# A change to a kernel

A Trainium2 kernel in raw Bass. Each change is traced through the code before it is run; then its result is given, and at the end why.

## The inputs

From the reference program:

~~~python
kernel_name = 'mk_macaron_d1_jaxref_r8_c6a4de'
~~~

The reference program's inputs, by name, type and shape:

~~~text
L0_attn_x: float32 [8, 1024, 128]
L0_attn_Wq: float32 [128, 128]
L0_attn_Wk: float32 [128, 128]
L0_attn_Wv: float32 [128, 128]
L0_attn_Wo: float32 [128, 128]
L0_attn_bo: float32 [128]
L0_ffn_Wg: float32 [8, 128, 512]
L0_ffn_Wu: float32 [8, 128, 512]
L0_ffn_Wd: float32 [8, 512, 128]
~~~

## The kernel

This version passes the check below. Parts that the changes do not touch are left out, as marked.

~~~python
from collections import defaultdict
from contextlib import ExitStack
import concourse.bass as bass
from concourse import mybir
P = 128
F32 = mybir.dt.float32
F16 = mybir.dt.float16
BF16 = mybir.dt.bfloat16
I32 = mybir.dt.int32
ALU = mybir.AluOpType
ACT = mybir.ActivationFunctionType
AX = mybir.AxisListType
LN_EPS = 1e-5
ATT_EPS = 1e-5
HEADS = 16
W_EXP = 4
MIN_EXP = 40
H_EXP = 2 * (7 + W_EXP + 1) - 15
EXP_MASK = 0x7F800000
# ... lines 20 to 25 left out
SPARE = 680
def macaron_program(nc, x_d, wq_d, wk_d, wv_d, wo_d, bo_d, wg_d, wu_d, wd_d, out_d):
    B, L, E = x_d.shape
    X, _, FF = wg_d.shape
    D = E // HEADS
    T = 512
    TT = T // P
    BB = L // T
    NB = B * BB
    SL = FF // P
    NC = X * SL
    NP = 4
# ... lines 38 to 52 stand in the diff
    seg_of = {fb: s for s, fb in enumerate(segs)}
    NS = len(segs)
    NU = NS * NC
# ... lines 56 to 66 left out
    pe_at, act_at, dve_at, pool_at, sp_at = (defaultdict(list) for _ in range(5))
    load, pair, held = defaultdict(int), {}, {}
# ... lines 69 to 78 left out
    def vector(t, kind, i, n, two=False):
        while True:
            share = room(t, n)
            if share and not (two and any(pair.get(u) == "pool" for u in share)):
                break
            t += 1
        for u, part in share.items():
            load[u] += part
            if two:
                pair[u] = "dve"
        dve_at[t].append((kind, i))
        end = max(share)
        return end + (SPARE - load[end] < 192)
# ... lines 92 to 97 left out
    def take(t, kind, i, then=None):
        while t in held or t + 1 in held or (then and room(t + 1, T + 64) is None):
            t += 1
        held[t] = held[t + 1] = (kind, i)
# ... lines 102 to 125 left out
    load.update({t: -(T + 64) for t in range(NF)})
    def first_use(x):
        return units.index((0, SL * x))
    for x in range(X):
# ... lines 130 to 136 stand in the diff
                else:
                    pool_at[t].append(("w" + w + "_lo", x))
# ... lines 139 to 155 stand in the diff
            for e in range(2, 2 * NZ - 1):
                results(ends_at[e] + LAG + 1, e)
        elif s > 1:
# ... lines 159 to 163 left out
            t = take(NU + LAG + 1, "out_T", s + 2 * NZ - 2, "resid")
        if f == 2:
            sp_at[t].append(("out", s + 2 * NZ - 2))
# ... lines 167 to 174 stand in the diff
        t = vector(t + 4 + i, "watt_lo", i, 256) - 3 - i
    sp_at[t + 7].append(("watt_turn", 0))
    def att_head(b, at):
# ... lines 178 to 211 left out
        for half in range(2):
# ... lines 213 to 215 left out
        for half in range(2):
# ... lines 217 to 268 left out
    down_in, made = defaultdict(list), 0
    for t in range(LAG, LAST):
        while made < min(NU, t - LAG + 1 - owed[t]) and not (t == made + LAG and made in starts):
            down_in[t].append(made)
            made += 1
# ... lines 274 to 281 stand in the diff
    with ExitStack() as ctx:
        def sb(name, shape, dt=F32):
            return ctx.enter_context(nc.sbuf_tensor(name, shape, dt))
        wg_hi, wg_lo = sb("wg_hi", [P, NC * P], F16), sb("wg_lo", [P, NC * P], F16)
        wu_hi, wu_lo = sb("wu_hi", [P, NC * P], F16), sb("wu_lo", [P, NC * P], F16)
        wd_hi, wd_lo = sb("wd_hi", [P, NC * P], F16), sb("wd_lo", [P, NC * P], F16)
        x_tok = sb("x_tok", [P, NB * TT, E])
# ... lines 289 to 293 left out
        raw_g, raw_u, raw_d = (arena[:, i * n_raw:(i + 1) * n_raw] for i in range(3))
# ... lines 295 to 314 left out
        xn_hi, xn_lo, xa_hi, xa_lo = xn[:, :, 0, :], xn[:, :, 1, :], xa[:, :, 0, :], xa[:, :, 1, :]
        xn_tok = sb("xn_tok", [P, 2, T])
        half_tok = sb("half_tok", [P, 4, 2, T], F16)
        stats = sb("stats", [P, 4, TT, 6])
        mean_var = sb("mean_var", [P, 4, TT, 2])
        var_eps, rstd = sb("var_eps", [P, 4, TT]), sb("rstd", [P, 4, TT])
# ... lines 321 to 327 stand in the diff
        den_all = sb("den_all", [P, HEADS * L // P])
        warm = sb("warm", [P, TT])
        scal = sb("scal", [P, 96])
        amax_part = sb("amax_part", [P, 3, 2])
        def col(i):
            return scal[:, i:i + 1]
        def cells(j, k, m=1):
            return scal[:, 13 * j + k:13 * j + k + m]
        amax_row, amax_all, pow2, scale, unscale = ([cells(j, k) for k in range(13)] for j in range(5))
        G, U, DN, Q, K, V, O = (0, 3, 6), (1, 4, 7), (2, 5, 8), 9, 10, 11, 12
# ... lines 338 to 345 left out
        psum = [ctx.enter_context(nc.psum_tensor(f"bank{i}", [P, T], F32)) for i in range(8)]
        NG, NUP = 3, 3
        gate_ps, up_ps, down_ps, misc_ps = psum[0:3], psum[3:6], psum[6], psum[7]
# ... lines 349 to 353 left out
        def sem(name):
            if name not in sems:
                sems[name] = ctx.enter_context(nc.semaphore(name))
            return sems[name]
        x_rows = x_d.rearrange("b l e -> (b l) e")
        out_rows = out_d.rearrange("b l e -> (b l) e")
        def block_rows(rows, blk):
            return rows[blk * T:(blk + 1) * T, :].rearrange("(t p) e -> p t e", p=P)
        def x_block(blk):
            return x_tok[:, blk * TT:(blk + 1) * TT, :]
        def x_flat(blk):
            return x_block(blk).rearrange("p t e -> p (t e)")
# ... lines 366 to 377 stand in the diff
        @block.sync
        def _(sp):
            def load_x(blk):
                sp.dma_start(x_block(blk), block_rows(x_rows, blk)).then_inc(sem(f"x_in{blk}"), 16)
            def turn_out(kind, i, to):
                sp.wait_ge(sem("turn"), evac[kind, i])
# ... lines 384 to 388 left out
            def load_w(w, i):
                pair = slice(i * X // NP, (i + 1) * X // NP)
                if w < 2:
                    sp.dma_start(piece(w, i).rearrange("p (x f) -> p x f", f=FF),
                                 (wg_d, wu_d)[w][pair, :, :].rearrange("x e f -> e x f")).then_inc(sem(f"w{w}_in{i}"), 16)
                else:
                    sp.dma_start(piece(w, i).rearrange("p (c e) -> p c e", e=E),
# ... lines 396 to 403 stand in the diff
            for i, src in enumerate((wq_d, wk_d, wv_d, wo_d)):
                sp.dma_start(watt_raw[i][:, :], src).then_inc(sem(f"watt_in{i}"), 16)
            sp.dma_start(bo_col, bo_d.rearrange("(e a) -> e a", a=1)).then_inc(sem("bo_in"), 16)
            for blk in range(2, NB):
                load_x(blk)
            for n in range(FIRST, LAST):
                for kind, i in sp_at[n]:
                    if kind == "T":
                        sp.wait_ge(sem("lo"), i - 1)
                        if i >= NX:
                            sp.wait_ge(sem("up"), seg_end[i - NX])
# ... lines 415 to 417 left out
                    elif kind == "att_T":
                        sp.wait_ge(sem("att_lo"), i + 1)
                        if i >= BB:
                            sp.wait_ge(sem("proj_v"), i - BB + 1)
# ... lines 422 to 424 left out
                    elif kind == "store_k":
                        sp.wait_ge(sem("phi_k"), BB * (i + 1))
                        sp.dma_start(rep_d[i, 0, :, :], ka).then_inc(sem("store_k"), 16)
                    elif kind == "store_q":
                        sp.wait_ge(sem("phi_q"), BB * (i + 1))
                        sp.dma_start(rep_d[i, 1, :, :], qa).then_inc(sem("store_q"), 16)
                    elif kind == "k_rep":
                        b, d = divmod(i, D)
                        sp.wait_ge(sem("store_k"), 16 * (b + 1))
                        if i >= NR:
                            sp.wait_ge(sem("k_v"), BB * (i - NR + 1))
                        src = rep_d[b, 0, :, :].rearrange("(h d) t -> h d t", d=D)[:, d:d + 1, :]
                        sp.dma_start(ring("k_rep", i), src.to_broadcast([HEADS, D, L])).then_inc(sem(f"k_rep{i % NR}"), 16)
# ... lines 438 to 448 left out
                    elif kind == "den_load":
                        sp.wait_ge(sem("den_store"), 16 * (i + 1))
                        if i:
                            sp.wait_ge(sem("wo"), BB * i)
                        sp.dma_start(rden, term_d[i, :, :, :].rearrange("c (h d) t -> (c h) (d t)", d=D)
                                     ).then_inc(sem("den_load"), 16)
                    elif kind == "rden_store":
                        sp.wait_ge(sem("recip"), 2 * (i + 1))
                        sp.dma_start(rden_d[i, :, :].rearrange("h (c t) -> c h t", c=D), den_all[:, :]
                                     ).then_inc(sem("rden_store"), 16)
                    elif kind == "rden_load":
                        sp.wait_ge(sem("rden_store"), 16 * (i + 1))
                        src = rden_d[i, :, :].rearrange("h (a t) -> h a t", a=1)
                        sp.dma_start(rden, src.to_broadcast([HEADS, D, L])).then_inc(sem("rden_load"), 16)
                    elif kind == "watt_turn":
                        sp.wait_ge(sem("watt_lo"), 4)
# ... lines 465 to 470 left out
                    elif kind == "out":
                        blk = segs[parts[i][0]][1]
                        if i < NE - 1:
                            sp.wait_ge(sem("resid"), 16 * (i + 1))
                            sp.dma_start(block_rows(out_rows, blk), x_block(blk)).then_inc(sem("out"), 16)
                        else:
                            for half in range(2):
                                sp.wait_ge(sem("resid_last"), half + 1)
                                sp.dma_start(block_rows(out_rows, blk)[:, cols(half, TT // 2), :],
                                             x_block(blk)[:, cols(half, TT // 2), :]).then_inc(sem("out"), 16)
            sp.wait_ge(sem("out"), 16 * (NB + 1))
        @block.tensor
        def _(pe):
            def take_turn(kind, i):
                before = turn[kind, i] - 1
                if before >= 0:
# ... lines 487 to 512 stand in the diff
                if n >= NG:
                    pe.wait_ge(sem("silu"), n - NG + 1)
                pe.matmul(bank[:, :], wg_hi[:, cols(c, P)], xn_hi[:, i, :], start=True, stop=False)
                pe.matmul(bank[:, :], wg_hi[:, cols(c, P)], xn_lo[:, i, :], start=False, stop=False)
# ... lines 517 to 522 left out
            def up(n):
# ... lines 524 to 535 left out
                pe.matmul(bank[:, :], wu_lo[:, cols(c, P)], xn_hi[:, i, :], start=False, stop=True).then_inc(sem("up"), 1)
            def down(n):
                s, c = units[n]
                i = n % NH
# ... lines 540 to 547 stand in the diff
                pe.matmul(down_ps[:, :], wd_hi[:, cols(c, P)], h_hi[:, i, :], start=first, stop=False)
                pe.matmul(down_ps[:, :], wd_hi[:, cols(c, P)], h_lo[:, i, :], start=False, stop=False)
                if s == 0 and c % SL == 0:
                    pe.wait_ge(low_of("d", c // SL), low_count("d", c // SL))
                pe.matmul(down_ps[:, :], wd_lo[:, cols(c, P)], h_hi[:, i, :], start=False, stop=last
                          ).then_inc(sem("down"), 1)
            def project(w, j):
                pe.matmul(misc_ps[:, :], watt_hi[w], xa_hi[:, j, :], start=True, stop=False)
                pe.matmul(misc_ps[:, :], watt_hi[w], xa_lo[:, j, :], start=False, stop=False)
                return pe.matmul(misc_ps[:, :], watt_lo[w], xa_hi[:, j, :], start=False, stop=True)
            def idle(k):
                for _ in range(k):
                    pe.matmul(gate_ps[0][:, 0:P], ones[:, :], ones[:, :], start=True, stop=True)
# ... lines 561 to 573 stand in the diff
                if NG <= n < NU:
                    gate_high(n)
                    gate_low(n)
# ... lines 577 to 583 left out
                for kind, i in pe_at[n]:
                    if kind == "out_T":
                        take_turn(kind, i)
                        for t in range(TT):
                            if t % 2 == 0:
                                pe.wait_ge(sem("down_evac"), i + 1 + t // 2)
                            made = pe.transpose((misc_ps, gate_ps[0])[t // 2][:, cols(t, P)], down_sb[:, cols(t, P)], ident[:, :])
# ... lines 591 to 597 stand in the diff
                        take_turn(kind, i)
                        project(1, i % BB).then_inc(sem("proj_k"), 1)
                    elif kind == "proj_q":
                        take_turn(kind, i)
# ... lines 602 to 605 left out
                    elif kind == "wo":
                        pe.wait_ge(sem("out_lo"), i // BB + 1)
                        take_turn(kind, i)
                        j = cols(i % BB)
                        pe.matmul(misc_ps[:, :], watt_hi[3], out_hi[:, j], start=True, stop=False)
                        pe.matmul(misc_ps[:, :], watt_hi[3], out_lo[:, j], start=False, stop=False)
# ... lines 612 to 634 stand in the diff
                    act.wait_ge(sem("h"), n - 2)
                act.activation(silu_sb[:, n % 3, :], gate_ps[n % NG][:, :], ACT.Silu, scale=unscale[G[group(n)]]
                               ).then_inc(sem("silu"), 1)
            def high(n):
# ... lines 639 to 641 left out
                act.activation(h_hi[:, n % NH, :], up_ps[n % NUP][:, :] if n >= NF else h_sb(n), ACT.Copy).then_inc(sem("h_hi"), 1)
            def down_evac(e):
# ... lines 644 to 647 left out
                if e < NE - 1:
                    act.activation(down_sb[:, :], down_ps[:, :], ACT.Copy, scale=out_scale[min(e // 2, NZ)]).then_inc(sem("down_evac"), 1)
                else:
                    for half in range(2):
                        act.activation(down_sb[:, cols(half, T // 2)], down_ps[:, cols(half, T // 2)], ACT.Copy,
# ... lines 653 to 665 stand in the diff
                if 0 <= n < NU:
                    silu(n)
                if 0 <= n - 1 < NU:
                    high(n - 1)
                for kind, i in act_at[n]:
                    if kind == "wg_hi":
                        weight_high("g", wg_hi, raw_g, G, i)
                    elif kind == "wu_hi":
                        weight_high("u", wu_hi, raw_u, U, i)
                    elif kind == "wd_hi":
                        weight_high("d", wd_hi, raw_d, DN, i)
# ... lines 677 to 690 stand in the diff
                    elif kind == "att_norm":
                        a, t = divmod(i, TT)
                        if t == 0:
# ... lines 694 to 697 left out
                    elif kind == "att_hi":
                        act.wait_ge(sem("att_norm"), TT * (i + 1))
                        if i >= BB:
                            act.wait_ge(sem(f"xa_T{i % BB}"), 16 * (i // BB))
                        act.activation(half_tok[:, 2 + i % 2, 0, :], xn_tok[:, 1, :], ACT.Copy).then_inc(sem("att_hi"), 1)
                    elif kind == "k_evac":
# ... lines 704 to 710 left out
                        act.activation(kl[:, cols(j)], misc_ps[:, :], ACT.Relu, scale=unscale[K]).then_inc(sem("k_evac"), 1)
                    elif kind == "q_evac":
# ... lines 713 to 718 left out
                        act.activation(ql[:, cols(j)], misc_ps[:, :], ACT.Relu, scale=unscale[Q]).then_inc(sem("q_evac"), 1)
                    elif kind == "v_evac":
# ... lines 721 to 724 left out
                        act.activation(v_T[:, cols(b % 2 * BB + j)], misc_ps[:, :], ACT.Copy).then_inc(sem("v_evac"), 1)
                    elif kind == "out_hi":
                        act.wait_ge(sem("att_out"), BB * (i // BB + 1))
                        j = cols(i % BB)
                        act.activation(out_hi[:, j], num[:, j], ACT.Copy).then_inc(sem("out_hi"), 1)
# ... lines 730 to 745 left out
                    elif kind == "watt_hi":
                        act.wait_ge(sem("watt_scale"), 1)
                        act.activation(watt_half[:, i, :], watt_raw[i][:, :], ACT.Copy, scale=scale[Q + i]
                                       ).then_inc(sem("watt_hi"), 1)
        @block.vector
        def _(dve):
            def norm_stats(blk, k, out):
# ... lines 753 to 758 stand in the diff
                    made = dve.bn_aggr(mean_var[:, k, t, :], stats[:, k, t, :])
                made.then_inc(sem(out), 1)
# ... lines 761 to 788 stand in the diff
                dve.reciprocal(cells(3, k, m), cells(4, k, m)).then_inc(sem(out), 1)
            def weight_scale(i):
# ... lines 791 to 802 stand in the diff
                dve.wait_ge(sem(f"w{w}_hi"), x + 1)
                dve.scalar_tensor_tensor(lo[:, cols(x, FF)], raw[:, cols(x, FF)], scale[of[(x >= 2) + (x >= 4)]], hi[:, cols(x, FF)],
                                         ALU.mult, ALU.subtract).then_inc(low_of(w, x), 1)
            def h(n):
# ... lines 807 to 810 left out
                elif n == N_ALL:
                    dve.wait_ge(sem("h_scales"), 1)
                if NHF <= n < NF:
                    dve.wait_ge(sem("h_lo_first"), n - NHF + 1)
                dve.scalar_tensor_tensor(up_ps[n % NUP][:, :] if n >= NF else h_sb(n), silu_sb[:, n % 3, :],
                                         (h_scale if n >= N_ALL else h_first)[group(n)],
                                         up_ps[n % NUP][:, :],
                                         ALU.mult, ALU.mult).then_inc(sem("h"), 1)
# ... lines 819 to 824 left out
                    dve.wait_ge(sem("turn_out"), 16 * (P // Q32) * (evac[kind, i] - 1))
                dve.transpose(turn_sb[:, :], down_sb[:, :]).then_inc(sem("turn"), 1)
            chain = {"scale": 0}
# ... lines 828 to 847 stand in the diff
                if NF <= n - 1 < NU:
                    low(n - 1)
# ... lines 850 to 869 stand in the diff
                        dve.wait_ge(sem("out_scale"), NZ + 1)
                        dve.reciprocal(out_rec, out_scale[NZ]).then_inc(sem("out_rec"), 1)
                        dve.wait_ge(sem("out_rec"), 1)
                        for z in range(NZ):
                            made = dve.tensor_scalar(h_scale[z], out_scale[z], out_rec, h_first[z], ALU.mult, ALU.mult)
# ... lines 875 to 881 stand in the diff
                        if f == 1:
                            dve.wait_ge(sem(f"x_in{blk}"), 16)
                        else:
                            dve.wait_ge(sem("att_resid"), 16 * (blk + 1))
# ... lines 886 to 894 left out
                    elif kind == "resid":
                        for half in range(2):
                            x, bank = x_flat(segs[-1][1])[:, cols(half, T // 2)], (misc_ps, gate_ps[0])[half]
                            dve.wait_ge(sem("out_T"), half + 1)
                            dve.tensor_tensor(x, bank[:, cols(half, T // 2)], x, ALU.add).then_inc(sem("resid_last"), 1)
# ... lines 900 to 931 left out
                    elif kind == "den":
                        b, half = divmod(i, 2)
# ... lines 934 to 936 left out
                        dve.tensor_reduce(den_all[:, cols(half, P // 2)], rden.rearrange("p (d t) -> p t d", d=D)[:, cols(half, P // 2), :],
                                          AX.X, ALU.add).then_inc(sem("den"), 1)
                    elif kind == "recip":
                        b, half = divmod(i, 2)
                        dve.wait_ge(sem("den_eps"), b + 1)
                        dve.reciprocal(den_all[:, cols(half, P // 2)], den_all[:, cols(half, P // 2)]).then_inc(sem("recip"), 1)
                    elif kind == "watt_max":
                        for j in (2 * i, 2 * i + 1):
# ... lines 945 to 960 stand in the diff
                        dve.wait_ge(sem("watt_scale"), 1)
                        dve.tensor_tensor(out_unscale, unscale[V], unscale[O], ALU.mult).then_inc(sem("out_unscale"), 1)
                    elif kind == "watt_lo":
                        dve.wait_ge(sem("watt_hi"), i + 1)
                        dve.scalar_tensor_tensor(watt_half[:, 4 + i, :], watt_raw[i][:, :], scale[Q + i], watt_half[:, i, :],
                                                 ALU.mult, ALU.subtract).then_inc(sem("watt_lo"), 1)
        @block.gpsimd
        def _(pool):
            def row_scale(k, of, i):
                pool.wait_ge(sem(of + "mean_var"), i + 1)
                pool.tensor_scalar(var_eps[:, k, :], mean_var[:, k, :, 1], LN_EPS, None, ALU.add).then_inc(sem("pool_step"), 1)
                pool.tensor_scalar(shift[:, k, :], mean_var[:, k, :, 0], -1.0, None, ALU.mult)
                chain["step"] += 1
                pool.wait_ge(sem("pool_step"), chain["step"])
                pool.tensor_tensor(rstd[:, k, :], var_eps[:, k, :], minus_half[:, :], ALU.pow).then_inc(sem("pool_step"), 1)
                chain["step"] += 1
                pool.wait_ge(sem("pool_step"), chain["step"])
                pool.tensor_tensor(shift[:, k, :], shift[:, k, :], rstd[:, k, :], ALU.mult).then_inc(sem(of + "shift"), 1)
            chain = {"step": 0}
            def weight_low(w, hi, lo, raw, x):
                pool.wait_ge(sem(f"w{w}_scaled"), low_count(w, x))
                pool.tensor_tensor(lo[:, cols(x, FF)], raw[:, cols(x, FF)], hi[:, cols(x, FF)], ALU.subtract
                                   ).then_inc(low_of(w, x), 1)
            def low(n):
                pool.wait_ge(sem("h_hi"), n + 1)
                if n >= NH:
# ... lines 987 to 1008 stand in the diff
                for kind, i in pool_at[n]:
                    if kind == "wg_lo":
                        weight_low("g", wg_hi, wg_lo, raw_g, i)
# ... lines 1012 to 1015 left out
                    elif kind == "resid":
                        blk = segs[parts[i][0]][1]
                        pool.wait_ge(sem("turn_out"), 16 * (P // Q32) * evac["down", i])
                        if i:
# ... lines 1020 to 1025 stand in the diff
                        row_scale(2 + i % 2, "att_", i)
                    elif kind == "lo":
                        pool.wait_ge(sem("hi"), i - 1)
                        pool.tensor_tensor(half_tok[:, i % 2, 1, :], xn_tok[:, 0, :], half_tok[:, i % 2, 0, :], ALU.subtract
                                           ).then_inc(sem("lo"), 1)
                    elif kind == "att_lo":
                        pool.wait_ge(sem("att_hi"), i + 1)
                        pool.tensor_tensor(half_tok[:, 2 + i % 2, 1, :], xn_tok[:, 1, :], half_tok[:, 2 + i % 2, 0, :],
                                           ALU.subtract).then_inc(sem("att_lo"), 1)
# ... lines 1035 to 1040 left out
                    elif kind == "out_lo":
                        for j in range(BB):
                            pool.wait_ge(sem("out_hi"), BB * i + j + 1)
                            made = pool.tensor_tensor(out_lo[:, cols(j)], num[:, cols(j)], out_hi[:, cols(j)], ALU.subtract)
                        made.then_inc(sem("out_lo"), 1)
                    elif kind == "q_z":
# ... lines 1047 to 1049 left out
                        pool.tensor_tensor(ql[:, cols(j)], qa[:, cols(j)], kl[:, cols(j)], ALU.mult).then_inc(sem("q_z"), 1)
# ... lines 1051 to 1101 left out
~~~

## The check

Each version is built for the chip and then run in the instruction-level simulator with its race detector on. The run must end, and the outputs must be finite and agree with the reference within bounds. A version can fail by a data race, a semaphore race, a deadlock, NaN or inf, wrong values, a read of memory that it has not written, or a refusal by the build. The simulator fills memory that was never written with NaN and refuses most reads of bytes that still belong to an earlier tile.

## Change 1, to the kernel above

~~~diff
--- before.py
+++ after.py
@@ -38,15 +38,16 @@
     CUTS = (0, NC // NP, 2 * NC // NP, NC)
     NZ = len(CUTS) - 1
     assert E == P and BB == 2 and FF % P == 0 and L % T == 0 and X % NP == 0
-    MAXIMA = [(-1, "w_diag", 1), (1, "w_scale", 1), (4, "w_max", (0, 1)), (5, "w_max", (1, 1)),
-              (6, "w_max", (2, 1)), (7, "w_diag", 2), (11, "w_scale", 2), (16, "w_max", (0, 2)),
+    MAXIMA = [(-1, "w_max", (2, 0)), (1, "w_scale", 2), (3, "stats", 1), (3, "aggr", 1), (4, "norm_second", 1),
+              (5, "w_max", (0, 1)), (6, "xn_lo", 1), (7, "w_max", (1, 1)), (8, "w_max", (2, 1)),
+              (11, "w_scale", 3), (16, "w_max", (0, 2)),
               (17, "w_max", (0, 3)), (18, "w_max", (1, 2)), (19, "w_max", (1, 3)), (20, "w_max", (2, 2)),
-              (21, "w_max", (2, 3)), (21, "w_diag", 3), (25, "w_scale", 3), (40, "h_scales", 0)]
-    WARM = (22, 4, 9)
-    SPREADS = [(1, 1), (10, 2), (25, 3)]
-    LATE = {("g", 1): 0, ("u", 1): 1, ("d", 0): 2, ("d", 1): 6, ("g", 2): 12, ("u", 2): 13, ("g", 3): 14, ("u", 3): 15, ("d", 2): 17}
+              (21, "w_max", (2, 3)), (21, "w_rows", 4), (25, "w_scale", 4), (40, "h_scales", 0)]
+    WARM = (13, 2, 3)
+    SPREADS = [(1, "spread", 2), (5, "norm_T", 1), (10, "spread", 3), (25, "spread", 4)]
+    LATE = {("g", 1): -1, ("u", 1): 0, ("d", 0): 2, ("d", 1): 6, ("g", 2): 12, ("u", 2): 13, ("g", 3): 14, ("u", 3): 15, ("d", 2): 17}
     VECTOR_LOW = {(w, x): SL * x + (16 if x >= 4 else 8) + v for w, v in (("g", -5), ("u", -4), ("d", 1)) for x in range(4 - (w == "d"), X)}
-    VECTOR_LOW.update({("g", 2): 13, ("d", 2): 18, ("d", 0): 2})
+    VECTOR_LOW.update({("g", 2): 13, ("d", 2): 18, ("d", 0): 2, ("u", 1): 1})
     order = [(1, 0), (1, 1), (1, 2), (1, 3), (2, 0), (1, 4), (2, 1), (1, 5), (2, 2), (1, 6), (1, 7)]
     order += [(2, b) for b in range(3, B)]
     segs = [(f, b * BB + j) for f, b in order for j in range(BB)]
@@ -130,7 +131,8 @@
         for w, lead in (("g", -6), ("u", -5), ("d", 0)):
             t = LATE.get((w, x), max(first_use(x) + lead, 0))
             if x or w == "d":
-                act_at[t].append(("w" + w + "_hi", x))
+                if (w, x) != ("g", 1):
+                    act_at[t].append(("w" + w + "_hi", x))
                 if (w, x) in VECTOR_LOW:
                     dve_at[VECTOR_LOW[w, x]].append(("w" + w + "_lo", x))
                     load[VECTOR_LOW[w, x]] += SPARE
@@ -139,17 +141,15 @@
     for t, kind, i in MAXIMA:
         dve_at[t].append((kind, i))
         load[t] += SPARE
-    for t, i in SPREADS:
-        held[t - 1] = held[t] = ("spread", i)
-        pe_at[t].append(("spread", i))
+    for t, kind, i in SPREADS:
+        held[t - 1] = held[t] = (kind, i)
+        pe_at[t].append((kind, i))
+    pool_at[3].append(("rstd_second", 1))
+    act_at[6].append(("xn_hi", 1))
     def blocks_of(b):
         return range(b * BB, (b + 1) * BB)
     for s, (f, blk) in enumerate(segs):
         if s == 1:
-            pe_at[1].append(("norm_T", 1))
-            act_at[1].append(("xn_hi", 1))
-            dve_at[1].append(("xn_lo", 1))
-            load[1] += T + 64
             normed[""] = NF
             for e in range(2):
                 results(ends_at[e] + LAG + 1, e)
@@ -167,8 +167,6 @@
     t = NF - 10
     for i in range(2):
         t = vector(t + 3, "watt_max", i, SPARE)
-    for i in range(2):
-        t = vector(t + 1, "watt_diag", i, SPARE)
     t = take(t + 1, "watt_spread", 0, "watt_scale")
     for i in range(4):
         act_at[t + 3 + i].append(("watt_hi", i))
@@ -274,8 +272,8 @@
     assert made == NU
     consumer = {"out_T": "resid", "proj_k": "k_evac", "proj_q": "q_evac",
                 "proj_v": "v_evac", "wo": "wo_evac",
-                "watt_spread": "watt_scale", "spread": "w_scale"}
-    turns = [("spread", 0)]
+                "watt_spread": "watt_scale", "spread": "w_scale", "norm_T": "lo_first"}
+    turns = [("spread", 0), ("spread", 1)]
     turns += [held[t] for t in sorted(held) if held.get(t - 1) != held[t]]
     turn = {use: i for i, use in enumerate(turns)}
     evac = {(kind, i): n + 1 for n, (_, kind, i) in enumerate(sorted(evacs))}
@@ -321,7 +319,7 @@
         shift = sb("shift", [P, 4, TT])
         minus_half = sb("minus_half", [P, TT])
         ident, ones = sb("ident", [P, P]), sb("ones", [P, P])
-        ones_half, max_diag = sb("ones_half", [P, P], BF16), sb("max_diag", [P, 4, P], BF16)
+        ident_half = sb("ident_half", [P, P], BF16)
         watt_raw = [sb(f"w{w}_raw", [P, P]) for w in "qkvo"]
         watt_half, watt_turned = sb("watt_half", [P, 8, P], F16), sb("watt_turned", [P, 8, P], F16)
         watt_hi, watt_lo = ([watt_turned[:, 4 * z + i, :] for i in range(4)] for z in range(2))
@@ -366,12 +364,14 @@
         def cols(j, n=T):
             return slice(j * n, (j + 1) * n)
         def by_vector(w, x):
-            return x == 0 and w != "d" or (w, x) in VECTOR_LOW
+            return (w, x) == ("u", 0) or (w, x) in VECTOR_LOW
         def low_of(w, x):
             return sem(f"w{w}_lo" if by_vector(w, x) else f"w{w}_lo_pool")
         def low_count(w, x):
             return sum(by_vector(w, y) == by_vector(w, x) for y in range(x + 1))
-        SPREAD = [(0, 2), (2, 1), (3, 3), (6, 3)]
+        SPREAD = [(0, 1), (1, 1), (2, 1), (3, 3), (6, 3)]
+        def top_half(j):
+            return amax_row[j].bitcast(BF16)[:, 1:2].to_broadcast([P, P])
         def added(r):
             return 16 * (r // D * (D - 1) + r % D)
         block = ctx.enter_context(nc.Block())
@@ -396,8 +396,9 @@
                                  wd_d[pair, :, :].rearrange("x (j p) e -> p (x j) e", p=P)).then_inc(sem(f"w{w}_in{i}"), 16)
             for w in range(2):
                 load_w(w, 0)
+            sp.wait_ge(sem("x_in0"), 16)
+            load_w(2, 0)
             load_x(1)
-            load_w(2, 0)
             for i in range(1, NP):
                 for w in range(3):
                     load_w(w, i)
@@ -487,26 +488,42 @@
                     was, k = turns[before]
                     pe.wait_ge(sem(consumer[was]), k + 1)
             def spread(i):
-                pe.wait_ge(sem("w_diag"), i + 1)
+                k, m = SPREAD[i]
+                if i == 4:
+                    pe.wait_ge(sem("w_row"), 1)
+                else:
+                    pe.wait_ge(sem("w_max"), (1, 2, 3, 6)[i])
                 take_turn("spread", i)
-                m = SPREAD[i][1]
-                pe.matmul(misc_ps[:, 0:m * P], ones_half[:, :], max_diag[:, 0:m, :].rearrange("p m q -> p (m q)"),
-                          start=True, stop=True).then_inc(sem("spread"), 1)
-            def norm_T(s):
-                if s:
-                    pe.wait_ge(sem("lo_first"), 1)
-                    pe.wait_ge(sem("norm_second"), 1)
-                else:
-                    pe.wait_ge(sem("norm"), TT)
+                for j in range(m):
+                    made = pe.matmul(misc_ps[:, cols(j, P)], top_half(k + j), ident_half[:, :], start=True, stop=True)
+                made.then_inc(sem("spread"), 1)
+            def norm_T_first():
                 for t in range(TT):
+                    pe.wait_ge(sem("norm_first"), t + 1)
                     made = pe.transpose(down_ps[:, cols(t, P)], xn_tok[:, 0, cols(t, P)], ident[:, :])
                 made.then_inc(sem("norm_T"), 1)
+            def norm_T_second():
+                pe.wait_ge(sem("norm_second"), 1)
+                take_turn("norm_T", 1)
+                for t in range(TT):
+                    made = pe.transpose(misc_ps[:, cols(t, P)], xn_tok[:, 0, cols(t, P)], ident[:, :])
+                made.then_inc(sem("norm_T"), 1)
+            def gates_first():
+                for n in range(NG):
+                    if n == 0:
+                        pe.wait_ge(sem("xn_hi"), 1)
+                        pe.wait_ge(sem("wg_first"), 1)
+                    elif n == NG - 1:
+                        pe.wait_ge(sem("wg_hi"), 1)
+                    pe.matmul(gate_ps[n][:, :], wg_hi[:, cols(n, P)], xn_hi[:, 0, :], start=True, stop=False)
+                spread(1)
+                pe.wait_ge(sem("lo_first"), 1)
+                for n in range(NG):
+                    pe.matmul(gate_ps[n][:, :], wg_hi[:, cols(n, P)], xn_lo[:, 0, :], start=False, stop=False)
             def gate_high(n):
                 s, c = units[n]
                 i, bank = s % NX, gate_ps[n % NG]
-                if n == 0:
-                    pe.wait_ge(sem("lo_first"), 1)
-                elif c == 0:
+                if c == 0:
                     pe.wait_ge(sem("lo_first"), 2) if s == 1 else pe.wait_ge(sem(f"xn_T{i}"), 16 * (s // NX))
                 if s == 0 and c % SL == 0:
                     pe.wait_ge(sem("wg_hi"), c // SL + 1)
@@ -540,8 +557,6 @@
                 pe.wait_ge(sem("h_lo"), n - NF + 1) if n >= NF else pe.wait_ge(sem("h_lo_first"), n + 1)
                 if s == 0 and c % SL == 0:
                     pe.wait_ge(sem("wd_hi"), c // SL + 1)
-                if n == 0:
-                    pe.wait_ge(sem("lo_first"), 2)
                 if n and n in starts:
                     pe.wait_ge(sem("down_evac"), starts.index(n))
                 first, last = n in starts, n + 1 in ends_at
@@ -561,13 +576,11 @@
             pe.wait_ge(sem("pool_half"), 1)
             idle(WARM[0])
             pe.wait_ge(sem("pool_const"), 1)
-            pe.wait_ge(sem("pool_ones"), 1)
-            norm_T(0)
+            spread(0)
             idle(WARM[1])
-            spread(0)
+            norm_T_first()
             idle(WARM[2])
-            for n in range(NG):
-                gate_high(n)
+            gates_first()
             for n in range(NG):
                 gate_low(n)
             for n in range(FIRST, LAST):
@@ -591,7 +604,7 @@
                             if t % 2:
                                 made.then_inc(sem("out_T"), 1)
                     elif kind == "norm_T":
-                        norm_T(i)
+                        norm_T_second()
                     elif kind == "proj_k":
                         pe.wait_ge(sem(f"xa_T{i % BB}"), 16 * (i // BB + 1))
                         pe.wait_ge(sem("watt_turned"), 16)
@@ -612,23 +625,29 @@
                         pe.matmul(misc_ps[:, :], watt_lo[3], out_hi[:, j], start=False, stop=True
                                   ).then_inc(sem("wo"), 1)
                     elif kind == "watt_spread":
-                        pe.wait_ge(sem("watt_diag"), 2)
+                        pe.wait_ge(sem("watt_row"), 4)
                         take_turn(kind, i)
-                        pe.matmul(misc_ps[:, :], ones_half[:, :], max_diag.rearrange("p m q -> p (m q)"),
-                                  start=True, stop=True).then_inc(sem("watt_spread"), 1)
+                        for j in range(4):
+                            made = pe.matmul(misc_ps[:, cols(j, P)], top_half(Q + j), ident_half[:, :], start=True, stop=True)
+                        made.then_inc(sem("watt_spread"), 1)
         @block.scalar
         def _(act):
             def norm(blk, t, k, out):
                 act.activation(xn_tok[:, k // 2, cols(t, P)], x_tok[:, blk * TT + t, :], ACT.Identity,
                                bias=shift[:, k, t:t + 1], scale=rstd[:, k, t:t + 1]).then_inc(sem(out), 1)
-            def weight_high(w, hi, raw, of, x):
+            def high_half(w, hi, raw, of, x):
                 z = (x >= 2) + (x >= 4)
-                act.wait_ge(sem("w_scale"), z + 1 + (w == "d" or z > 0))
+                act.wait_ge(sem("w_scale"), 3 + z if z else "gud".index(w) + 1)
                 act.activation(hi[:, cols(x, FF)], raw[:, cols(x, FF)], ACT.Copy, scale=scale[of[z]]
                                ).then_inc(sem(f"w{w}_hi"), 1)
+            def scaled(w, raw, of, x):
+                z = (x >= 2) + (x >= 4)
+                act.activation(raw[:, cols(x, FF)], raw[:, cols(x, FF)], ACT.Copy, scale=scale[of[z]]
+                               ).then_inc(sem(f"w{w}_scaled"), 1)
+            def weight_high(w, hi, raw, of, x):
+                high_half(w, hi, raw, of, x)
                 if not by_vector(w, x):
-                    act.activation(raw[:, cols(x, FF)], raw[:, cols(x, FF)], ACT.Copy, scale=scale[of[z]]
-                                   ).then_inc(sem(f"w{w}_scaled"), 1)
+                    scaled(w, raw, of, x)
             def silu(n):
                 act.wait_ge(sem("gate"), n + 1)
                 if n >= 3:
@@ -653,13 +672,18 @@
                                        scale=out_scale[NZ]).then_inc(sem("down_evac"), 1)
             act.wait_ge(sem("pool_half"), 1)
             act.activation(warm[:, :], minus_half[:, :], ACT.Silu)
-            act.wait_ge(sem("shift"), 1)
-            for t in range(TT):
-                norm(0, t, 0, "norm")
             act.wait_ge(sem("norm_T"), 1)
             act.activation(xn_hi[:, 0, :], down_ps[:, :], ACT.Copy).then_inc(sem("xn_hi"), 1)
-            weight_high("g", wg_hi, raw_g, G, 0)
+            act.wait_ge(sem("w_scale"), 1)
+            for half in range(2):
+                j = cols(half, FF // 2)
+                act.activation(wg_hi[:, j], raw_g[:, j], ACT.Copy, scale=scale[G[0]]).then_inc(sem(("wg_first", "wg_hi")[half]), 1)
+            act.wait_ge(sem("wg_hi"), 1)
+            scaled("g", raw_g, G, 0)
+            high_half("g", wg_hi, raw_g, G, 1)
             weight_high("u", wu_hi, raw_u, U, 0)
+            act.wait_ge(sem("wg_hi"), 2)
+            scaled("g", raw_g, G, 1)
             for n in range(FIRST, LAST):
                 if n - LAG in ends_at:
                     down_evac(ends_at.index(n - LAG))
@@ -677,14 +701,14 @@
                     elif kind == "norm":
                         k, t = divmod(i, TT)
                         if t == 0:
-                            act.wait_ge(sem("shift"), k + 1)
-                            act.wait_ge(sem("lo"), k - 2) if k > 2 else act.wait_ge(sem("norm_T"), k)
+                            act.wait_ge(sem("shift"), k - 1)
+                            act.wait_ge(sem("lo"), k - 2) if k > 2 else act.wait_ge(sem("norm_T"), 2)
                         norm(segs[k][1], t, k % 2, "norm")
                     elif kind == "xn_hi":
-                        act.wait_ge(sem("norm_T"), i + 1)
-                        act.activation(xn_hi[:, i, :], down_ps[:, :], ACT.Copy).then_inc(sem("xn_hi"), 1)
+                        act.wait_ge(sem("norm_T"), 2)
+                        act.activation(xn_hi[:, i, :], misc_ps[:, :], ACT.Copy).then_inc(sem("xn_hi"), 1)
                     elif kind == "hi":
-                        act.wait_ge(sem("norm"), TT * i)
+                        act.wait_ge(sem("norm"), TT * (i - 1))
                         if i >= 4:
                             act.wait_ge(sem(f"xn_T{i % NX}"), 16 * ((i - 2) // NX))
                         act.activation(half_tok[:, i % 2, 0, :], xn_tok[:, 0, :], ACT.Copy).then_inc(sem("hi"), 1)
@@ -753,6 +777,9 @@
                 for t in range(TT):
                     made = dve.bn_stats(stats[:, k, t, :], x_tok[:, blk * TT + t, :])
                 made.then_inc(sem(out), 1)
+            def norm_tile(blk, k, t):
+                return dve.tensor_scalar(xn_tok[:, 0, cols(t, P)], x_tok[:, blk * TT + t, :], mean_var[:, k, t, 0:1],
+                                         rstd[:, k, t:t + 1], ALU.subtract, ALU.mult)
             def norm_aggr(k, done, value, out):
                 dve.wait_ge(sem(done), value)
                 for t in range(TT):
@@ -761,28 +788,21 @@
             def piece_max(w, i, to):
                 dve.wait_ge(sem(f"w{w}_in{i}"), 16)
                 dve.tensor_reduce(to, piece(w, i), AX.X, ALU.max, apply_absolute_value=True).then_inc(sem("w_max"), 1)
-            def diagonal(i):
+            def row_maxima(i):
                 k, m = SPREAD[i]
-                dve.wait_ge(sem("w_max"), (2, 3, 6, 12)[i])
-                if i > 2:
-                    dve.tensor_reduce(cells(0, k, m), amax_part[:, :, :], AX.X, ALU.max).then_inc(sem("w_row"), 1)
-                    dve.wait_ge(sem("w_row"), i - 2)
-                if i:
-                    dve.wait_ge(sem("spread"), i)
-                for j in range(k, k + m):
-                    made = dve.tensor_scalar(pow2[j].bitcast(I32), amax_row[j].bitcast(I32), EXP_MASK, None, ALU.bitwise_and)
-                made.then_inc(sem("pow2_row"), 1)
-                dve.wait_ge(sem("pow2_row"), i + 1)
-                for j in range(m):
-                    made = dve.tensor_scalar(max_diag[:, j, :], ident[:, :], pow2[k + j], None, ALU.mult)
-                made.then_inc(sem("w_diag"), 1)
+                dve.wait_ge(sem("w_max"), 12)
+                dve.tensor_reduce(cells(0, k, m), amax_part[:, :, :], AX.X, ALU.max).then_inc(sem("w_row"), 1)
             def take_scale(k, m, out):
                 made = dve.tensor_reduce(cells(1, k, m), misc_ps[:, 0:m * P].rearrange("p (m q) -> p m q", q=P), AX.X, ALU.max)
                 made.then_inc(sem("scale_step"), 1)
                 chain["scale"] += 1
                 dve.wait_ge(sem("scale_step"), chain["scale"])
+                dve.tensor_scalar(cells(2, k, m).bitcast(I32), cells(1, k, m).bitcast(I32), EXP_MASK, None, ALU.bitwise_and
+                                  ).then_inc(sem("scale_step"), 1)
+                chain["scale"] += 1
+                dve.wait_ge(sem("scale_step"), chain["scale"])
                 for j in range(k, k + m):
-                    made = dve.tensor_scalar(unscale[j], amax_all[j], 2.0 ** -MIN_EXP, 2.0 ** -W_EXP, ALU.max, ALU.mult)
+                    made = dve.tensor_scalar(unscale[j], pow2[j], 2.0 ** -MIN_EXP, 2.0 ** -W_EXP, ALU.max, ALU.mult)
                 made.then_inc(sem("scale_step"), 1)
                 chain["scale"] += 1
                 dve.wait_ge(sem("scale_step"), chain["scale"])
@@ -791,12 +811,12 @@
                 dve.wait_ge(sem("spread"), i + 1)
                 take_scale(*SPREAD[i], "w_scale")
             def group_scales(z):
-                dve.wait_ge(sem("w_scale"), 1 + z + (z > 0))
+                dve.wait_ge(sem("w_scale"), 3 + z if z else 2)
                 dve.tensor_scalar(h_first[z], scale[G[z]], 2.0 ** -H_EXP, None, ALU.mult)
                 dve.tensor_scalar(gu_unscale[z], unscale[G[z]], unscale[U[z]], 0.5 * 2.0 ** H_EXP, ALU.mult, ALU.mult
                                   ).then_inc(sem("h_first"), 1)
             def group_out(z):
-                dve.wait_ge(sem("w_scale"), 2 + z)
+                dve.wait_ge(sem("w_scale"), 3 + z)
                 dve.wait_ge(sem("h_first"), z + 1)
                 dve.tensor_scalar(out_scale[z], gu_unscale[z], unscale[DN[z]], None, ALU.mult).then_inc(sem("out_scale"), 1)
             def weight_low(w, hi, lo, raw, of, x):
@@ -828,20 +848,19 @@
             dve.wait_ge(sem("x_in0"), 16)
             norm_stats(0, 0, "stats")
             norm_aggr(0, "stats", 1, "mean_var")
-            for w in range(2):
-                piece_max(w, 0, amax_row[w])
-            dve.wait_ge(sem("pool_const"), 1)
-            diagonal(0)
-            dve.wait_ge(sem("x_in1"), 16)
-            norm_stats(1, 1, "stats")
-            norm_aggr(1, "stats", 2, "mean_var")
+            dve.wait_ge(sem("mean_var"), 1)
+            dve.tensor_scalar(var_eps[:, 0, :], mean_var[:, 0, :, 1], LN_EPS, None, ALU.add).then_inc(sem("var_first"), 1)
+            piece_max(0, 0, amax_row[G[0]])
+            dve.wait_ge(sem("rstd_first"), 1)
+            for t in range(TT):
+                norm_tile(0, 0, t).then_inc(sem("norm_first"), 1)
+            weight_scale(0)
+            piece_max(1, 0, amax_row[U[0]])
             dve.wait_ge(sem("xn_hi"), 1)
             dve.tensor_tensor(xn_lo[:, 0, :], down_ps[:, :], xn_hi[:, 0, :], ALU.subtract).then_inc(sem("lo_first"), 1)
-            weight_scale(0)
+            weight_scale(1)
             group_scales(0)
-            weight_low("g", wg_hi, wg_lo, raw_g, G, 0)
             weight_low("u", wu_hi, wu_lo, raw_u, U, 0)
-            piece_max(2, 0, amax_row[DN[0]])
             for n in range(FIRST, LAST):
                 if 0 <= n < NU:
                     h(n)
@@ -850,20 +869,26 @@
                 for kind, i in dve_at[n]:
                     if kind == "w_max":
                         w, j = i
-                        piece_max(w, j, amax_row[3 + w] if j == 1 else amax_part[:, w, j - 2:j - 1])
+                        piece_max(w, j, amax_row[3 * j + w] if j < 2 else amax_part[:, w, j - 2:j - 1])
                     elif kind == "wg_lo":
                         weight_low("g", wg_hi, wg_lo, raw_g, G, i)
                     elif kind == "wu_lo":
                         weight_low("u", wu_hi, wu_lo, raw_u, U, i)
                     elif kind == "wd_lo":
                         weight_low("d", wd_hi, wd_lo, raw_d, DN, i)
-                    elif kind == "w_diag":
-                        diagonal(i)
+                    elif kind == "w_rows":
+                        row_maxima(i)
                     elif kind == "w_scale":
                         weight_scale(i)
-                        if i > 1:
-                            group_scales(i - 1)
-                        group_out(i - 1)
+                        if i > 2:
+                            group_scales(i - 2)
+                        group_out(i - 2)
+                    elif kind == "norm_second":
+                        dve.wait_ge(sem("rstd_second"), 1)
+                        dve.wait_ge(sem("norm_T"), 1)
+                        for t in range(TT):
+                            made = norm_tile(1, 1, t)
+                        made.then_inc(sem("norm_second"), 1)
                     elif kind == "h_scales":
                         dve.wait_ge(sem("out_scale"), NZ)
                         dve.tensor_reduce(out_scale[NZ], scal[:, 74:74 + NZ], AX.X, ALU.max).then_inc(sem("out_scale"), 1)
@@ -875,7 +900,7 @@
                         made.then_inc(sem("h_scales"), 1)
                     elif kind == "xn_lo":
                         dve.wait_ge(sem("xn_hi"), i + 1)
-                        dve.tensor_tensor(xn_lo[:, i, :], down_ps[:, :], xn_hi[:, i, :], ALU.subtract
+                        dve.tensor_tensor(xn_lo[:, i, :], misc_ps[:, :], xn_hi[:, i, :], ALU.subtract
                                           ).then_inc(sem("lo_first"), 1)
                     elif kind == "stats":
                         f, blk = segs[i]
@@ -945,16 +970,6 @@
                             dve.wait_ge(sem(f"watt_in{j}"), 16)
                             dve.tensor_reduce(amax_row[Q + j], watt_raw[j][:, :], AX.X, ALU.max, apply_absolute_value=True
                                               ).then_inc(sem("watt_row"), 1)
-                    elif kind == "watt_diag":
-                        if i == 0:
-                            dve.wait_ge(sem("watt_row"), 4)
-                            dve.tensor_scalar(cells(2, Q, 4).bitcast(I32), cells(0, Q, 4).bitcast(I32), EXP_MASK, None,
-                                              ALU.bitwise_and).then_inc(sem("watt_pow2"), 1)
-                            dve.wait_ge(sem("spread"), 4)
-                        dve.wait_ge(sem("watt_pow2"), 1)
-                        for j in (2 * i, 2 * i + 1):
-                            made = dve.tensor_scalar(max_diag[:, j, :], ident[:, :], pow2[Q + j], None, ALU.mult)
-                        made.then_inc(sem("watt_diag"), 1)
                     elif kind == "watt_scale":
                         dve.wait_ge(sem("watt_spread"), 1)
                         take_scale(Q, 4, "watt_scale")
@@ -987,22 +1002,19 @@
                     pool.wait_ge(sem("down"), n - NH + 1)
                 pool.tensor_tensor(h_lo[:, n % NH, :], h_sb(n), h_hi[:, n % NH, :], ALU.subtract).then_inc(sem("h_lo_first"), 1)
             pool.memset(ident[:, :], 0.0).then_inc(sem("pool_zero"), 1)
+            pool.memset(ident_half[:, :], 0.0).then_inc(sem("pool_zero"), 1)
             pool.memset(ones[:, :], 1.0)
-            pool.memset(ones_half[:, :], 1.0).then_inc(sem("pool_ones"), 1)
             pool.memset(att_eps, ATT_EPS)
             pool.memset(minus_half[:, :], -0.5).then_inc(sem("pool_half"), 1)
-            pool.wait_ge(sem("pool_zero"), 1)
-            pool.affine_select(out=ident[:, :], in_=ident[:, :], compare_op=ALU.not_equal, fill=1.0,
-                               base=0, pattern=[[-1, P]], channel_multiplier=1).then_inc(sem("pool_const"), 1)
+            pool.wait_ge(sem("pool_zero"), 2)
+            for eye in (ident, ident_half):
+                made = pool.affine_select(out=eye[:, :], in_=eye[:, :], compare_op=ALU.not_equal, fill=1.0,
+                                          base=0, pattern=[[-1, P]], channel_multiplier=1)
+            made.then_inc(sem("pool_const"), 1)
             pool.wait_ge(sem("pool_half"), 1)
-            row_scale(0, "", 0)
-            row_scale(1, "", 1)
-            pool.wait_ge(sem("norm_T"), 1)
-            pool.wait_ge(sem("shift"), 2)
-            for t in range(TT):
-                made = pool.tensor_scalar(xn_tok[:, 0, cols(t, P)], x_tok[:, TT + t, :], rstd[:, 1, t:t + 1],
-                                          shift[:, 1, t:t + 1], ALU.mult, ALU.add)
-            made.then_inc(sem("norm_second"), 1)
+            pool.wait_ge(sem("var_first"), 1)
+            pool.tensor_tensor(rstd[:, 0, :], var_eps[:, 0, :], minus_half[:, :], ALU.pow).then_inc(sem("rstd_first"), 1)
+            weight_low("g", wg_hi, wg_lo, raw_g, 0)
             for n in range(FIRST, LAST):
                 if 0 <= n - 1 < NF:
                     low(n - 1)
@@ -1020,6 +1032,11 @@
                             pool.wait_ge(sem("resid"), 16 * i)
                         pool.dma_start(x_block(blk), turn_d[i, :, :].rearrange("(t p) e -> p t e", p=P), accum_op=ALU.add
                                        ).then_inc(sem("resid"), 16)
+                    elif kind == "rstd_second":
+                        pool.wait_ge(sem("mean_var"), 2)
+                        pool.tensor_scalar(var_eps[:, 1, :], mean_var[:, 1, :, 1], LN_EPS, None, ALU.add).then_inc(sem("var_second"), 1)
+                        pool.wait_ge(sem("var_second"), 1)
+                        pool.tensor_tensor(rstd[:, 1, :], var_eps[:, 1, :], minus_half[:, :], ALU.pow).then_inc(sem("rstd_second"), 1)
                     elif kind == "rstd":
                         row_scale(i % 2, "", i)
                     elif kind == "att_rstd":
~~~

### Trace

1. Hunks in order.
- MAXIMA, WARM, SPREADS, LATE, VECTOR_LOW: five spreads, block 1's norm moves to slots 3 to 6, `("u",1)` low moves to VectorE.
- `("g",1)` high leaves act_at; `rstd_second` and `xn_hi` are scheduled; `watt_diag` is removed.
- `turns` gains `("spread",1)` and `norm_T` (consumer `lo_first`); `ident_half` replaces `ones_half` and `max_diag`.
- `by_vector("g",0)` becomes false; new `top_half`; SP load order changes.
- PE: `spread`, `norm_T_first` (down_ps), `norm_T_second` (misc_ps), `gates_first`; `down` loses its `lo_first >= 2` wait.
- ACT: new prologue; `shift` and `norm` counts change.
- DVE: `norm_tile`, `row_maxima`, mask moved into `take_scale`, new prologue.
- Pool: `ident_half`, `rstd_first`, `rstd_second`, g0 low.

2. Shapes. `low_of(w, x)` runs x over X, and groups split at 2 and 4 with NP = 4. CUTS at NC/4 and NC/2 then give X = 8, two experts per piece. LATE and `SL * x + 8 + v` suggest SL = 4, and `FF // 2` = 256 covers n = 0, 1. `gates_first` waits `wg_first` at n = 0 and `wg_hi >= 1` at n = 2, matching the halves.

3. `w_max` counts. Prologue g0 → 1, u0 → 2, slot -1 (2,0) → 3, slots 5, 7, 8 → 6, slots 16 to 21 → 12. Spread waits (1, 2, 3, 6) and `row_maxima` waits 12. Cells: `3*j + w` gives 2 for (2,0) and 3, 4, 5 for j = 1, equal to SPREAD's starts. `w_row` has one increment, and spread 4 waits 1. `watt_row >= 4` follows four reduces.

4. `top_half`. It is a bf16 view of the upper half of an fp32 cell, 2 bytes past a word boundary, which is element-aligned. It is broadcast with step 0 along the free dim as the stationary operand. out[m, n] = row max of partition n, so the reduce over q gives the global max, truncated. Truncation keeps the exponent, and the mask then gives the same power of two. The partition step is one row. On a zero free step for TensorE the Trainium skill does not say; this stays open. Each j matmul has `start=True` in disjoint columns with no accumulation, so cleared bits lose nothing.

5. Turns on misc_ps: spread0, spread1, spread2 (slot 1), norm_T (5), spread3 (10), then later users. `take_turn("norm_T",1)` waits `w_scale >= 3`, which follows spread 2's read. Spread 3 waits `lo_first >= 2`, raised by xn_lo(1), which follows `xn_hi >= 2`. Both readers of the bank are finished before it is rewritten. ACT and DVE readers are serialised by `xn_hi`.

6. Removed wait in `down`. down_ps now holds only block 0's transpose, read by ACT and then by DVE (`lo_first` 1). `gates_first` waits `lo_first >= 1` ahead of every down on PE, so that covers it.

7. `w_scale` counts: 1 = g0, 2 = u0, 3 = d0, 4 = group 1, 5 = group 2. `high_half` waits 1, 2, 3 for z = 0 and 4, 5 otherwise. `group_scales` waits 2, 4, 5 and `group_out` waits 3, 4, 5. All match, and NZ = 3 `group_out` calls remain.

8. In-place scaling of raw_g. `scaled("g",0)` follows `wg_hi >= 1`; `scaled("g",1)` follows `wg_hi >= 2`. DVE's `piece_max` read is ordered through `w_scale`. Pool g0 waits `wg_scaled >= low_count` = 1 and g1 waits 2; g2 is on VectorE and g3 waits 3. u1 on DVE waits `wu_hi >= 2` and is counted 2 on `wu_lo`. Unscaled raw_u is used, since `by_vector` skips `scaled`. Counts agree.

9. Deadlock in the prologue? PE spread0 needs DVE g0 max. `norm_first` needs `rstd_first`, which needs `var_first`. ACT `xn_hi` needs `norm_T` 1, and `wg_first` needs `w_scale` 1. Spread1 needs u0 max and `w_scale` 1. DVE lo_first precedes `weight_scale(1)`. No cycle.

10. Deadlock in slots 3 to 7? DVE slot 3: h(3), stats, aggr. Pool slot 3: low(2), `rstd_second`. DVE slot 4: norm_second. PE slot 5: norm_T. ACT slot 6: silu(6), high(5), `weight_high` for `("d",1)`, then xn_hi. DVE slot 6: h(6), then xn_lo. Each wait points at an earlier or equal slot, and segment 1's first gate is at NC = 32.

11. `shift`. The old prologue's `row_scale(0)` and `row_scale(1)` are gone, so block k gives count k - 1. `norm` waits k - 1, which matches. The `norm` count for block i drops by TT, and `hi` waits `TT*(i-1)`. For k = 2, `norm_T >= 2` frees xn_tok row 0. `row_scale(i % 2, "", i)` waits `mean_var >= i+1`, which still counts blocks 0 and 1.

12. The generic `stats` and `aggr` handlers now run with i = 1. Their bodies (lines 886 to 894) are mostly left out. The visible part waits `x_in1`. A write-after-read guard there may wait on `shift`, and its constant is not changed in the diff. Previously, stats for block i reusing slot i % 2 was covered by `shift >= i-1` if such a guard exists. With the count now lagging by two, an unchanged wait of `shift >= i-1` at i = 2 would need row_scale(2), which needs `mean_var >= 3`. That would be a cycle, but the line is unseen and no finding rests on it.

13. Slot 0 reuse by block 2. Aggr(2) rewrites `mean_var[:,0]`, read by DVE's own `norm_tile` much earlier, with waits in between on PE results derived from it. Pool's `row_scale(0,"",2)` rewrites `rstd[:,0]` after `mean_var >= 3`, which follows those reads on DVE. For slot 1, Pool reads `mean_var[:,1]` before `rstd_second`, which DVE waits for. Closed.

14. `norm_tile(1,1,t)` reads `mean_var[:,1]`, written by aggr on DVE. It is ordered through `mean_var >= 2`, then Pool, then `rstd_second`. Its write to xn_tok waits `norm_T >= 1`. In `take_scale` each dependent step has a `scale_step` wait.

15. Pool constants. Both memsets raise `pool_zero` and only the value 2 is awaited. `pool_const` rides on the second `affine_select`. PE waits it before spread0 and before the transposes. The selects touch different tiles, each core on its own partitions. `ones` is read by `idle` after `pool_half`, as before.

16. SP's new `x_in0 >= 16` wait: block 0's load is issued outside the printed lines. It is not in `range(2, NB)`, so it must precede this point or sit on another queue, because DVE already waits on it.

17. Weighing. No printed line yields a certain fault: semaphore counts, bank turns and in-place writes all close. Open items are the broadcast bf16 stationary operand, where a build refusal is possible, and the unseen stats and aggr guards. The riskiest new access is the transposes into misc_ps at slot 5, closed by `take_turn("norm_T", 1)` before and by `lo_first >= 2` after. The forecast is a pass.

Verdict before the run: it passes the check (chance of passing: 66 in 100).

### Result

The version passed the check. It also gave the right result on a Trainium2 chip.

## Why change 1 passed

A near version failed with a data race:

~~~text
PsumBankConflict: PSUM bank conflict (core 0): Activation READ(bank6) and the earlier PE WRITE(bank6) both use PSUM bank 6, partitions 0-31, and nothing orders them: the earlier instruction is PE instruction #20 and engine Activation is only synchronized with PE instructions through #18.
Prior Instruction I-1023 :  PE Matmult wait:S[norm_first]>=4 out=[dt.float32@bank6_set+384:[[512, 128], [1, 128]]] in=[dt.float32@ident_set:[[128, 128], [1, 128]], dt.float32@xn_tok_set+384:[[1024, 128], [1, 128]]] start_tensor_calc=True stop_tensor_calc=True is_transpose=True tile_size=(128, 128) tile_position=(0, 0)  update:S[norm_T]++1
[cut]
~~~

From that version to this one (the hunks that bear on the fault; 2 others are left out):

~~~diff
--- before.py
+++ after.py
@@ -502,6 +502,5 @@
                     pe.wait_ge(sem("norm_first"), t + 1)
                     made = pe.transpose(down_ps[:, cols(t, P)], xn_tok[:, 0, cols(t, P)], ident[:, :])
-                    if t % 2:
-                        made.then_inc(sem("norm_T"), 1)
+                made.then_inc(sem("norm_T"), 1)
             def norm_T_second():
                 pe.wait_ge(sem("norm_second"), 1)
@@ -674,16 +673,15 @@
             act.wait_ge(sem("pool_half"), 1)
             act.activation(warm[:, :], minus_half[:, :], ACT.Silu)
-            for half in range(2):
-                j = cols(half, T // 2)
-                act.wait_ge(sem("norm_T"), half + 1)
-                made = act.activation(xn_hi[:, 0, j], down_ps[:, j], ACT.Copy)
-            made.then_inc(sem("xn_hi"), 1)
+            act.wait_ge(sem("norm_T"), 1)
+            act.activation(xn_hi[:, 0, :], down_ps[:, :], ACT.Copy).then_inc(sem("xn_hi"), 1)
             act.wait_ge(sem("w_scale"), 1)
             for half in range(2):
                 j = cols(half, FF // 2)
                 act.activation(wg_hi[:, j], raw_g[:, j], ACT.Copy, scale=scale[G[0]]).then_inc(sem(("wg_first", "wg_hi")[half]), 1)
+            act.wait_ge(sem("wg_hi"), 1)
             scaled("g", raw_g, G, 0)
             high_half("g", wg_hi, raw_g, G, 1)
             weight_high("u", wu_hi, raw_u, U, 0)
+            act.wait_ge(sem("wg_hi"), 2)
             scaled("g", raw_g, G, 1)
             for n in range(FIRST, LAST):
~~~

The most exposed place is bank 6 (`down_ps`) in the prologue. `norm_T_first` issues four transposes into that one bank, each gated by its own `norm_first` count. `made.then_inc(sem("norm_T"), 1)` sits after the loop, on the last transpose. ACT reads the bank only after `act.wait_ge(sem("norm_T"), 1)`, DVE's read follows `xn_hi >= 1`, and the `down` matmuls follow `lo_first >= 1` in `gates_first`.

The near version incremented under `if t % 2`, so `norm_T` reached 1 after t = 1. ACT then copied columns 0 to 255 while the transposes for t = 2 and 3 were still unordered with it. The message names this pair: Activation's read of bank6 against I-1023, the transpose at `bank6_set+384` (t = 3) waiting on `norm_first>=4`. It is PE instruction #20, while Activation was synchronized only through #18.

The deciding rule comes from the Trainium skill, "PSUM — Partial Sum Buffer": two engines must be kept apart per bank and quadrant, even on disjoint columns. A collision raises an error on trn2 and can return wrong data. The message applies the same rule. One increment on the last transpose covers all four, since the Trainium skill, "TensorE: Matmul & The Clock Gate", states that matmuls finish in program order.

The trace in hindsight. One claim does not hold: step 10 puts segment 1's first gate at NC = 32. The definition of `units` is left out, but `out_scale[min(e // 2, NZ)]`, the `2 * NZ - 2` offsets and the `16 if x >= 4 else 8` shift in `VECTOR_LOW` point to segments 0 and 1 alternating at each of the `CUTS`, which puts that gate at unit `NC // NP` = 8. That is still after `xn_lo` in slot 6, so the step's conclusion stands. Steps 5 and 6 decided it for the two banks. Step 6 closed the later `down` writes through `lo_first >= 1`, but did not quote `act.wait_ge(sem("norm_T"), 1)`, the line that keeps ACT off bank 6 until all four transposes finish. Step 17 named misc_ps as riskiest; the near version broke on down_ps.

Step 2 inferred X = 8 and SL = 4 without using the printed shapes, which give both, and step 10's NC = 32 rests on that. Steps 12 and 16 rested on left-out lines. The pass settles these two: no `shift` cycle, and `x_in0` is raised. The build accepted step 4's zero-step bf16 stationary operand, and the chip run gave right values.

To carry over. When a change signals part-way through a run of TensorE writes into one PSUM bank so that ScalarE or VectorE can start early, check that the reader's wait covers every write into that bank and quadrant that does not itself wait for the reader, not only the columns it reads.
